# A change to a kernel

A Trainium2 kernel in raw Bass. Each change is traced through the code before it is run; then its result is given, and at the end why.

## The inputs

From the reference program:

~~~python
kernel_name = 'mk_vit_tower_cls_d1_tok_img1024_r4_ad4f4f'
~~~

The reference program's inputs, by name, type and shape:

~~~text
x: float32 [32, 64, 256, 4]
cls_tok: float32 [1, 1, 256]
L0_tok_Wq_w: float32 [64, 64]
L0_tok_Wq_b: float32 [64]
L0_tok_Wk_w: float32 [64, 64]
L0_tok_Wk_b: float32 [64]
L0_tok_Wv_w: float32 [64, 64]
L0_tok_Wv_b: float32 [64]
L0_tok_w_bias: float32 [256, 256]
L0_tok_out_w: float32 [256, 256]
L0_tok_out_b: float32 [256]
L0_tok_ln_g: float32 [256]
L0_tok_ln_b: float32 [256]
L0_tok_local_mask: bool [256, 256]
L0_attn_basis_q: float32 [32, 256]
L0_attn_phase_q: float32 [256, 32]
L0_attn_amp_q: float32 [256, 32]
L0_attn_basis_k: float32 [32, 256]
L0_attn_phase_k: float32 [256, 32]
L0_attn_amp_k: float32 [256, 32]
L0_attn_basis_v: float32 [32, 256]
L0_attn_phase_v: float32 [256, 32]
L0_attn_amp_v: float32 [256, 32]
L0_attn_basis_o: float32 [32, 256]
L0_attn_phase_o: float32 [256, 32]
L0_attn_amp_o: float32 [256, 32]
L0_ffn_w12: float32 [8, 512, 256]
L0_ffn_w3: float32 [8, 256, 256]
L0_ffn_shared_w1: float32 [1024, 256]
L0_ffn_shared_w2: float32 [1024, 256]
L0_ffn_shared_w3: float32 [256, 1024]
L0_ffn_router_w: float32 [8, 256]
L0_ffn_expert_bias: float32 [8]
~~~

## The kernel

This version passes the check below. Parts that the changes do not touch are left out, as marked.

~~~python
from contextlib import ExitStack
import numpy as np
import concourse.bass as bass
from concourse import mybir
F32 = mybir.dt.float32
F32R = mybir.dt.float32r
U8 = mybir.dt.uint8
ALU = mybir.AluOpType
ACT = mybir.ActivationFunctionType
AX_X = mybir.AxisListType.X
B, C, L, H = 32, 64, 256, 4
D = C * H
P = 128
LT = L // P
FT = D // P
# ... lines 16 to 24 left out
N = L + 1
CLS = L
NE = 8
UH = 256
NS = 1024 // UH
NU = NS + NE
EPS = 1e-5
TWO_PI_1 = 6.28125
TWO_PI_2 = float(np.float32(0.0019350051879882812))
TWO_PI_3 = float(2 * np.pi - TWO_PI_1 - TWO_PI_2)
ROUND = 12582912.0
def build(nc, a, out):
    with ExitStack() as whole:
        def sem(name):
            return whole.enter_context(nc.semaphore(name))
        hscr = nc.dram_tensor("hscr", [B + 1, P, LT, D], F32, kind="Internal").ap()
        mv3 = whole.enter_context(nc.sbuf_tensor("mv3", [P, (B + 1) * LT, 2], F32))
        rs3 = whole.enter_context(nc.sbuf_tensor("rs3", [P, (B + 1) * LT], F32))
        eye = whole.enter_context(nc.sbuf_tensor("eye", [P, P], F32))
        mhalf = whole.enter_context(nc.sbuf_tensor("mhalf", [P, 2], F32))
        ps = whole.enter_context(nc.psum_tensor("ps", [P, 8, 512], F32))
# ... lines 46 to 52 stand in the diff
    pT = sb("pT", [P, NH, LT, N])
    spare = pT[:].rearrange("p h t l -> p (h t l)")
    at = [0]
    def temp(*shape):
        at[0] += int(np.prod(shape))
        assert at[0] <= NH * LT * N
        names = "abc"[:len(shape)]
        return spare[:, at[0] - int(np.prod(shape)):at[0]].rearrange(
            "p (%s) -> p %s" % (" ".join(names), " ".join(names)), **dict(zip(names, shape)))
    wbT, mskf = temp(LT, L), temp(LT, L)
    phs, amp, tr, tn = temp(D), temp(D), temp(D), temp(D)
    selw = temp(4, 4, P)
    bdf = temp(2, FT, P)
# ... lines 66 to 121 left out
    negc_ok, x_rows = sem("negc_ok"), sem("x_rows")
# ... lines 123 to 134 left out
    (c_load, c_set, d_step, half_ok, mask_ok, wb_ok, ew_ok, arg_ok, cos_ok, w_ok, clsvar_ok, clsrs_ok, clsz_ok, clsT_ps,
     clsT_ok, clsr_ps, clsr_ok, clsqkv_ps, spread_ok) = (
        sem(x) for x in ("c_load", "c_set", "d_step", "half_ok", "mask_ok", "wb_ok", "ew_ok", "arg_ok", "cos_ok", "w_ok",
                         "clsvar_ok", "clsrs_ok", "clsz_ok", "clsT_ps", "clsT_ok", "clsr_ps", "clsr_ok", "clsqkv_ps",
                         "spread_ok"))
    x_in, h2_out = sem("x_in"), sem("h2_out")
    q_ps, kv_ps, ek_ok, tq_ok, ekv_ok, sum_ps = (sem(x) for x in ("q_ps", "kv_ps", "ek_ok", "tq_ok", "ekv_ok", "sum_ps"))
    y_step, y_ok, h_ps, ln1, hn_ok, h_st, ln2, z_ok, zt_ps, zt_ok = (
        sem(x) for x in ("y_step", "y_ok", "h_ps", "ln1", "hn_ok", "h_st", "ln2", "z_ok", "zt_ps", "zt_ok"))
    p1, p2, hg_ok = sem("p1"), sem("p2"), sem("hg_ok")
    r_ps, r_ok, qk_ps, v_ps, v_ok, hi_ok, lo_ok, rep_ps, rep_ok, repd_ok = (
        sem(x) for x in ("r_ps", "r_ok", "qk_ps", "v_ps", "v_ok", "hi_ok", "lo_ok", "rep_ps", "rep_ok", "repd_ok"))
    negm_in = sem("negm_in")
    mx_ps, mx_ok, mt_ps, negm_ok = (sem(x) for x in ("mx_ps", "mx_ok", "mt_ps", "negm_ok"))
    pcr_ok, pc_ok = sem("pcr_ok"), sem("pc_ok")
    s_ps, s_ok, pv_ps, og_ok, ot_ps, rc_ok, on_ok, onT_ps, onT_ok, ro_ps, ro_ok, o_ps, h2_ok, ln3, clso_ok = (
        sem(x) for x in ("s_ps", "s_ok", "pv_ps", "og_ok", "ot_ps", "rc_ok", "on_ok", "onT_ps", "onT_ok",
# ... lines 152 to 161 left out
    def later(i):
        return not isinstance(i, int) or i > 0
# ... lines 164 to 184 left out
    def _(sp):
# ... lines 186 to 188 left out
        sp.dma_start(hscr[B], h2[:]).then_inc(h2_out, 16)
        def step(b, p):
            if has(b + 3):
                if later(b + 3):
                    sp.wait_ge(h_ps, b + 3)
                sp.dma_start(xs[0:C, :], a["x"][bass.ds(b + 3, 1)].rearrange("n c l h -> (n c) (l h)")).then_inc(x_in, 16)
            if has(b - 1):
                sp.wait_ge(h2_ok, b)
                sp.dma_start(hscr[bass.ds(b - 1, 1)].rearrange("n p t d -> p (n t) d"), h2[:]).then_inc(h2_out, 16)
            if has(b + 1):
                sp.wait_ge(negm_ok, b + 2)
                for k in range(2):
                    row = SLOT2 * k + STACKED
                    sp.dma_start(q2[(p + 1) % 2][row:row + 1, :, :].bitcast(F32),
                                 negr[(p + 1) % 2][k:NH:2, :].bitcast(F32)).then_inc(negm_in, 16)
        steps_of(sp, step)
        sp.wait_ge(h2_ok, B + 1)
        sp.dma_start(hscr[B], h2[:]).then_inc(h2_out, 16)
        sp.wait_ge(h2_out, 16 * (B + 2))
    @block.tensor
    def _(pe):
# ... lines 210 to 243 left out
        def turn(j):
            pe.wait_ge(z_ok, j + 1)
            for f in range(FT):
                for t in range(LT):
                    last = pe.transpose(ps[:, 2, f * L + t * P:f * L + (t + 1) * P], z[:, t, f * P:(f + 1) * P], eye[:])
            last.then_inc(zt_ps, 1)
# ... lines 250 to 280 left out
        def cls_tiles(m, p):
            if later(m):
                pe.wait_ge(negm_ok, m)
            for n, (hi, lo) in enumerate(((khi, klo), (qhi, qlo))):
                mm = [(x, y, f) for x, y in ((bdh, hi), (bdh, lo), (bdl, hi)) for f in range(FT)]
# ... lines 286 to 542 left out
    def _(dve):
# ... lines 544 to 592 left out
        def low(j, p, n):
            dve.wait_ge(hi_ok, 2 * j + n + 1)
            hi, lo = ((qhi, qlo), (khi, klo))[n]
            dve.tensor_tensor(lo[p % 2][:, :, 0:N], ps[:, 2:4, 0:N], hi[p % 2][:, :, 0:N], ALU.subtract).then_inc(lo_ok, 1)
# ... lines 597 to 599 left out
        def cls_tiles(m, p):
            dve.wait_ge(mx_ps, m * MXN + 1)
            dve.tensor_reduce(negc[:], ps[0:NH, 0, 0:N], AX_X, ALU.max, negate=True).then_inc(negc_ok, 1)
            dve.wait_ge(negc_ok, m + 1)
            dve.tensor_copy(negr[p % 2][0:NH, CLS:N], negc[:]).then_inc(mx_ok, 1)
# ... lines 605 to 607 left out
            dve.tensor_copy(pcr[p % 2][:], ps[0:NH, 1, 0:N]).then_inc(mx_ok, 1)
        def maxima(m, n):
            dve.wait_ge(mx_ps, m * MXN + n + 3)
            t, h = n // NH, n % NH
            dve.tensor_reduce(mx[:, t, h:h + 1], ps[:, n % 2, 0:N], AX_X, ALU.max, negate=True).then_inc(mx_ok, 1)
        def cls_shift(m, p):
            dve.wait_ge(negm_ok, m + 1)
            dve.tensor_tensor(pcr[p % 2][:], pcr[p % 2][:], negr[p % 2][0:NH, 0:N], ALU.add).then_inc(pcr_ok, 1)
        def normalise(b, t):
# ... lines 617 to 620 left out
            dve.tensor_tensor(on[:, t, :].rearrange("p (h d) -> p h d", d=HD), o[:, :, 0:HD],
                              rc[:, t * NH:(t + 1) * NH].rearrange("p (x o) -> p x o", o=1).broadcast_to([P, NH, HD]),
                              ALU.mult).then_inc(on_ok, 1)
            if t == LT - 1:
                dve.tensor_copy(clso[:, :, bass.ds(b, 1)], og[:, :, CLS:N]).then_inc(clso_ok, 1)
        def residual(b, p):
# ... lines 627 to 629 left out
            dve.tensor_tensor(flat(h2), bank(7), flat(hres[p % U]), ALU.add).then_inc(h2_ok, 1)
# ... lines 631 to 641 left out
        def step(b, p):
            for n in range(NH):
                if has(b + 1):
                    for i in range(mx_upto[n], mx_upto[n + 1]):
                        maxima(b + 1, i)
                if has(b + 2) and n == 4:
                    low(b + 2, p + 2, 1)
                if n == 0 and has(b + 2):
                    attn_norm(b + 2, p + 2)
                if n < LAG and n % 2 == 1 and has(b + 1):
                    take_stack(b + 1, p + 1, RN - LAG + n)
                if n > LAG and n % 2 == 1 and has(b + 2):
                    take_stack(b + 2, p + 2, n - LAG)
                if has(b - 1):
                    if n in (1, 2):
                        normalise(b - 1, n - 1)
                    if n == 5:
                        residual(b - 1, p - 1)
                    if n == 6:
                        ffn_stats(b - 1)
                if has(b + 1) and n == 14:
                    cls_shift(b + 1, p + 1)
                if has(b + 2) and n == 2:
                    low(b + 2, p + 2, 0)
                if has(b + 2) and n == 15:
                    cls_tiles(b + 2, p + 2)
                if has(b + 3):
                    if n in (5, 6):
                        mixer_ekv(b + 3, n - 5)
                    if n in (7, 8):
                        mixer_inverse(b + 3, n - 7)
                    if n == 9:
                        mixer_y(b + 3)
                    if n == 11:
                        mixer_stats(b + 3)
                    if n == 12:
                        mixer_norm(b + 3)
                    if n == 14:
                        attn_stats(b + 3, p + 3)
# ... lines 681 to 714 left out
        dve.tensor_scalar(tn[:], W[:], -1.0, float(np.pi / 2), ALU.mult, ALU.add).then_inc(arg_ok, 1)
        chain(dve.bn_stats(clsst[:], clsr[:]))
        chain(dve.bn_aggr(clsmv[:], clsst[:]))
        dve.tensor_scalar(clsrs[:], clsmv[:, 1:2], EPS, None, ALU.add).then_inc(clsvar_ok, 1)
        dve.wait_ge(clsrs_ok, 1)
        dve.tensor_scalar(clsz[:], clsr[:], clsmv[:, 0:1], clsrs[:], ALU.subtract, ALU.mult).then_inc(clsz_ok, 1)
# ... lines 721 to 728 left out
        dve.tensor_copy(rbc[:], rT[:, CLS:N].broadcast_to([3 * HARM, NH])).then_inc(clsr_ok, 1)
# ... lines 730 to 738 left out
        dve.tensor_tensor(vbd[:, :, 0:HD], ps[0:NH, 3, 0:D].rearrange("p (h d) -> p h d", d=HD),
                          vbdm[:].rearrange("p (h d) -> p h d", d=HD), ALU.mult).then_inc(spread_ok, 1)
# ... lines 741 to 745 left out
        dve.tensor_tensor(on[0:B, 0, :].rearrange("p (h d) -> p h d", d=HD), o[:, :, 0:HD],
                          rc[0:B, 0:NH].rearrange("p (x o) -> p x o", o=1).broadcast_to([B, NH, HD]),
                          ALU.mult).then_inc(on_ok, 1)
# ... lines 749 to 752 left out
        dve.tensor_tensor(h2[0:B, 0, :], ps[0:B, 7, 0:D], cls32[0:B, :], ALU.add).then_inc(h2_ok, 1)
# ... lines 754 to 756 left out
        dve.bn_aggr(mv3[:, B * LT, :], st3[:, 0, :]).then_inc(ln3, 1)
        dve.wait_ge(ln3, 5 * B + 2)
        dve.tensor_scalar(rs3[:], mv3[:, :, 1], EPS, None, ALU.add).then_inc(ln3, 1)
    @block.gpsimd
    def _(pool):
        flat = lambda t: t[:].rearrange("p t d -> p (t d)")
        def mixer_affine(b, p):
# ... lines 764 to 766 left out
            pool.tensor_tensor(flat(hn), flat(hn), lng[:], ALU.mult).then_inc(hg_ok, 1)
            pool.wait_ge(hg_ok, b + 1)
            if not isinstance(b, int) or b >= U:
                pool.wait_ge(h2_ok, b - U + 1)
            pool.tensor_tensor(flat(hres[p % U]), flat(hn), lnb[:], ALU.add).then_inc(h_st, 1)
            pool.wait_ge(ln2, b * 5 + 5)
            pool.tensor_tensor(rs2[:], rs2[:], mhalf[:], ALU.pow).then_inc(p2, 1)
        pool.wait_ge(mask_ok, 1)
        pool.wait_ge(c_load, LOADED)
        pool.tensor_tensor(wbT[:], wbT[:], mskf[:], ALU.mult).then_inc(wb_ok, 1)
        pool.wait_ge(half_ok, 1)
        pool.wait_ge(clsvar_ok, 1)
        pool.tensor_tensor(clsrs[:], clsrs[:], mhalf[0:1, 0:1], ALU.pow).then_inc(clsrs_ok, 1)
        for b in range(U):
            mixer_affine(b, b)
        with pool.Fori(0, B // U - 1) as i:
            for p in range(U):
# ... lines 784 to 790 stand in the diff
    K = B + 1
    TOP = 2
    REG = K * L + P
    NT = (TOP * K * L + NE * (P - 1)) // P + 1
    assert NT % 2 == 0
    UW = FT * 2 * UH + 2 * D
# ... lines 797 to 804 stand in the diff
    ebias = sb("ebias", [P, ONE])
    before = sb("before", [P, ONE, NE])
    earlierf = sb("earlierf", [P, P])
    earlier = sb("earlier", [P, P], F32R)
    ones = sb("ones", [P, P], F32R)
    region = sb("region", [P, ONE])
    rowid = sb("rowid", [P, 1])
    tileid = sb("tileid", [1, NT])
    hb = [sb("hb%d" % p, [P, LT, D]) for p in range(2)]
    z3 = [sb("z3_%d" % p, [P, LT, D]) for p in range(3)]
    zhi = [sb("zhi%d" % p, [P, FT, L], F32R) for p in range(2)]
    zlo = [sb("zlo%d" % p, [P, FT, L], F32R) for p in range(2)]
    sil = sb("sil", [P, 2, 2 * L])
    uu = sb("uu", [P, 3, 2 * L])
    raw2 = sb("raw2", [P, UW])
    RAW = 2
    raw = [uu[:].rearrange("p a b -> p (a b)"), raw2[:]]
# ... lines 822 to 828 stand in the diff
    gt = sb("gt", [P, ONE, NE])
    eq = sb("eq", [P, ONE, NE])
    rank = sb("rank", [P, ONE])
    gate = sb("gate", [P, ONE])
    mask = sb("mask", [P, ONE], F32R)
    filled = sb("filled", [P, ONE])
    slot = sb("slot", [P, ONE])
    smax = sb("smax", [P, LT])
    ssum = sb("ssum", [P, LT])
    hit = sb("hit", [P, TOP, ONE])
    two = sb("two", [P, LT, TOP])
    idx = [sb("idx%d" % p, [P, LT * TOP], I32) for p in range(3)]
    slots = sb("slots", [P, K * LT * TOP])
# ... lines 842 to 849 stand in the diff
    rows = sb("rows", [1, NT], I32)
    units = sb("units", [1, NT], I32)
    turns = sb("turns", [1, NT], I32)
    count = sb("count", [P, NE])
    ntile = sb("ntile", [P, NE])
    upto = sb("upto", [P, NE])
    ti = sb("list_ti", [1, NT])
    te = sb("list_te", [1, NT])
    tp = sb("list_tp", [1, NT])
    tq = sb("list_tq", [1, NT])
    mark = sb("mark", [P, 1])
    w_hi, w_lo, b_load, r_hi, r_lo = (sem(x) for x in ("w_hi", "w_lo", "b_load", "r_hi", "r_lo"))
    w_in = [sem("w_in0"), sem("w_in1")]
    hb_in, z3_ok, zt3_ps, zhi_ok, zlo_ok, lg_ps, th_ok, gt_step, gate_ok, pos_ps, rt_step, idx_ok, base_ok, kept = (
        sem(x) for x in ("hb_in", "z3_ok", "zt3_ps", "zhi_ok", "zlo_ok", "lg_ps", "th_ok", "gt_step", "gate_ok",
                         "pos_ps", "rt_step", "idx_ok", "base_ok", "kept"))
    zs_out = [sem("zs_out%d" % p) for p in range(3)]
    seen, tail_ok = sem("seen"), sem("tail_ok")
    tail_out, tab_step, tab_ok = sem("tail_out"), sem("tab_step"), sem("tab_ok")
    GS = 6
    consts = [(rwr, a["routerT"]), (ebias, a["ebias"]), (before, a["before"]), (earlierf, a["earlier"]),
              (region, a["region"]), (rowid, a["rowid"]), (tileid, a["tileid"])]
    def later(k):
        return not isinstance(k, int) or k > 0
    def norm(dve, k, h, z, done):
        for t in range(LT):
            c = k * LT + t
            mean = mv3[:, bass.ds(c, 1), 0:1].rearrange("p t m -> p (t m)")
            root = rs3[:, bass.ds(c, 1)]
            last = dve.tensor_scalar(z[:, t, :], h[:, t, :], mean, root, ALU.subtract, ALU.mult)
        last.then_inc(done, 1)
    with nc.Block() as block:
        @block.sync
        def _(sp):
            for dst, src in consts:
                sp.dma_start(dst[:], src).then_inc(b_load, 16)
            sp.dma_start(hb[0][:], hscr[0]).then_inc(hb_in, 16)
            sp.wait_ge(z3_ok, 1)
            sp.dma_start(hb[0][:], hscr[1]).then_inc(hb_in, 16)
            for u in range(NU):
# ... lines 890 to 893 left out
                sp.dma_start(hb[0][:], hscr[u + 2]).then_inc(hb_in, 16)
            with sp.Fori(NU + 2, K) as k:
                sp.wait_ge(z3_ok, k)
                sp.dma_start(hb[0][:], hscr[bass.ds(k, 1)].rearrange("n p t d -> p (n t) d")).then_inc(hb_in, 16)
# ... lines 898 to 910 left out
        def _(pe):
            def turn(k, p):
                pe.wait_ge(z3_ok, k + 1)
                if later(k):
                    pe.wait_ge(zlo_ok, k)
                for f in range(FT):
                    for t in range(LT):
                        last = pe.transpose(ps[:, 0, f * L + t * P:f * L + (t + 1) * P], z3[p][:, t, f * P:(f + 1) * P],
                                            eye[:])
                last.then_inc(zt3_ps, 1)
            def router(k):
# ... lines 922 to 925 left out
                for t in range(LT):
                    mm = [(z_, w_, f) for z_, w_ in ((zhi[0], rwh), (zlo[0], rwh), (zhi[0], rwl)) for f in range(FT)]
# ... lines 928 to 941 left out
            def step(k, p, n):
                if not last_(k, 1):
                    turn(k + 1, (p + 1) % 3)
                counts(k)
                if not last_(k, 1):
                    router(k + 1)
# ... lines 948 to 953 left out
        def _(act):
            def prepare(k):
                act.wait_ge(zt3_ps, k + 1)
                act.activation(zhi[0][:].rearrange("p f l -> p (f l)"), ps[:, 0, :], ACT.Copy).then_inc(zhi_ok, 1)
# ... lines 958 to 961 left out
            def step(k, p, n):
                if first(k, NU):
                    act.wait_ge(w_in[k % RAW], 16 * (k // RAW) + 16)
                    act.activation(whi[:, k, :], raw[k % RAW], ACT.Copy).then_inc(w_hi, 1)
                if not last_(k, 1):
                    prepare(k + 1)
            act.wait_ge(b_load, 16 * len(consts))
            act.activation(rwh[:].rearrange("p f e -> p (f e)"), rwr[:], ACT.Copy).then_inc(r_hi, 1)
# ... lines 970 to 972 left out
        def _(dve):
            def scores(k):
                dve.wait_ge(th_ok, k + 1)
                dve.tensor_scalar(sc[:], th[:], 0.5, 0.5, ALU.mult, ALU.add).then_inc(gt_step, 1)
                dve.wait_ge(gt_step, k * GS + 1)
                dve.tensor_tensor(key[:], sc[:], ebias[:], ALU.add).then_inc(gt_step, 1)
# ... lines 979 to 988 left out
                dve.tensor_tensor(f(eq), f(eq), f(before), ALU.mult).then_inc(gt_step, 1)
                dve.wait_ge(gt_step, k * GS + 4)
                dve.tensor_tensor(f(gt), f(gt), f(eq), ALU.add).then_inc(gt_step, 1)
                dve.wait_ge(gt_step, k * GS + 5)
                dve.tensor_reduce(rank[:], gt[:], AX_X, ALU.add).then_inc(gt_step, 1)
# ... lines 994 to 997 left out
            def places(k, p, n):
                dve.wait_ge(pos_ps, k + 1)
                dve.tensor_tensor(slot[:], ps[:, 2, 0:ONE], filled[:], ALU.add).then_inc(rt_step, 1)
                dve.wait_ge(rt_step, k * RS + 1)
                dve.tensor_tensor(filled[:].rearrange("p (t e) -> p t e", t=LT),
                                  ps[:, 2, ONE:ONE + NE].rearrange("p (o e) -> p o e", o=1).broadcast_to([P, LT, NE]),
                                  filled[:].rearrange("p (t e) -> p t e", t=LT), ALU.add).then_inc(base_ok, 1)
                dve.tensor_tensor(slot[:], slot[:], mask[:].bitcast(F32), ALU.mult).then_inc(rt_step, 1)
# ... lines 1006 to 1008 left out
                dve.tensor_reduce(ssum[:], by_t(slot[:]), AX_X, ALU.add).then_inc(rt_step, 1)
                dve.wait_ge(rt_step, k * RS + 3)
                dve.tensor_copy(two[:, :, 0], smax[:])
                dve.tensor_tensor(two[:, :, 1], ssum[:], smax[:], ALU.subtract).then_inc(rt_step, 1)
# ... lines 1013 to 1021 left out
                dve.tensor_scalar(idx[p][:], two[:].rearrange("p t c -> p (t c)"), 1.0, None,
                                  ALU.subtract).then_inc(idx_ok, 1)
# ... lines 1024 to 1028 left out
                dve.tensor_copy(slots[:, bass.ds(k * LT * TOP, LT * TOP)], idx[p][:]).then_inc(kept, 1)
# ... lines 1030 to 1034 left out
                dve.tensor_copy(gates[:, bass.ds(k * LT * TOP, LT * TOP)], gnow[:]).then_inc(kept, 1)
# ... lines 1036 to 1039 left out
            def step(k, p, n):
                scores(k)
                if not last_(k, 1):
                    low(k + 1)
                places(k, p, n)
                if not last_(k, 2):
                    if not first(k, 1):
                        dve.wait_ge(zs_out[(p + 2) % 3], 64 * n + (64 if p > 0 else 0))
                    dve.wait_ge(hb_in, k * 16 + 48)
                    norm(dve, k + 2, hb[0], z3[(p + 2) % 3], z3_ok)
# ... lines 1050 to 1095 left out
            at = lambda j: te[:, j:NT - 3 + j]
# ... lines 1097 to 1113 left out
        def _(pool):
            def step(k, p, n):
                if first(k, NU):
                    pool.wait_ge(w_hi, k + 1)
                    pool.tensor_tensor(wlo[:, k, :], raw[k % RAW], whi[:, k, :], ALU.subtract).then_inc(w_lo, 1)
                pool.wait_ge(idx_ok, k + 1)
                pool.tensor_tensor(mark[:], rowid[:], rowid[:], ALU.add).then_inc(seen, 1)
                for t in range(LT):
                    for c in range(TOP):
                        at = t * TOP + c
                        pool.indirect_dma_start(zs, bass.IndirectOffsetOnAxis(idx[p][:, at:at + 1], 0), z3[p][:, t, :],
                                                None).then_inc(zs_out[p], 16)
# ... lines 1126 to 1131 left out
            for p in range(3):
                pool.wait_ge(zs_out[p], 64 * (K // 3))
    z_in, y_out = [sem("z_in0"), sem("z_in1")], [sem("y_out0"), sem("y_out1")]
    xt_ps, xhi_ok, xlo_ok, x12_ps, xs_ok, xu_ok, xh_ps, xhh_ok, xhl_ok, xy_ps, xy_ok = (
        sem(x) for x in ("xt_ps", "xhi_ok", "xlo_ok", "x12_ps", "xs_ok", "xu_ok", "xh_ps", "xhh_ok", "xhl_ok",
                         "xy_ps", "xy_ok"))
    with nc.Block() as block:
# ... lines 1139 to 1153 left out
        def _(sp):
            def load(i, p):
                row = sp.value_load(rows[0:1, bass.ds(i, 1)], min_val=0, max_val=NE * REG - P)
                sp.dma_start(zin(p), zs[bass.ds(row, P), :]).then_inc(z_in[p % 2], 16)
            def step(i, p):
                if valid(i + 3):
                    sp.wait_ge(xt_ps, i + 2)
                    load(i + 3, p + 3)
                if valid(i - 2):
                    sp.wait_ge(xy_ok, i - 1)
                    sp.dma_start(ys[bass.ds((i - 2) * P, P), :], ysb(p)).then_inc(y_out[p % 2], 16)
# ... lines 1165 to 1176 left out
        def _(pe):
            def unit_of(i):
                return pe.value_load(units[0:1, i:i + 1], min_val=NS, max_val=NU - 1) if valid(i) else None
            def step(i, p, unit_in, unit_out):
# ... lines 1181 to 1188 left out
                if valid(i - 2):
# ... lines 1190 to 1193 left out
                    mm = [(h_, w_, c) for h_, w_ in ((hhi, whi), (hlo, whi), (hhi, wlo)) for c in range(2)]
                    for n, (h_, w_, c) in enumerate(mm):
                        at = FT * 2 * UH + c * D
# ... lines 1197 to 1208 left out
                if valid(i):
# ... lines 1210 to 1213 left out
                    mm = [(z_, w_, f) for z_, w_ in ((zhi, whi), (zlo, whi), (zhi, wlo)) for f in range(FT)]
# ... lines 1215 to 1221 left out
            with pe.Fori(0, (NT - 4) // 2) as i:
                code = pe.value_load(turns[0:1, bass.ds(2 * i + 3, 1)], min_val=0, max_val=NU ** 4 - 1)
                u = [(code // NU ** n) % NU for n in range(4)]
# ... lines 1225 to 1229 left out
        def _(act):
            def step(i, p):
                q = (p + 1) % 2
                if valid(i + 1):
                    act.wait_ge(xt_ps, i + 2)
                    if not isinstance(i, int) or i + 1 >= 2:
                        act.wait_ge(x12_ps, i)
                    act.activation(zhi[q][:, 0, :], ps[:, q, 0:D], ACT.Copy).then_inc(xhi_ok, 1)
                if valid(i - 2):
                    act.wait_ge(xy_ps, i - 1)
                    if not isinstance(i, int) or i - 2 >= 2:
                        act.wait_ge(y_out[p], 8 * (i - 2 - p))
                        act.wait_ge(xhl_ok, i - 3)
                    act.activation(ysb(p), ps[:, 6 + p, 0:D], ACT.Copy).then_inc(xy_ok, 1)
                if valid(i - 1):
                    act.wait_ge(xh_ps, i)
                    if not isinstance(i, int) or i - 1 >= 2:
                        act.wait_ge(xy_ps, i - 2)
                    act.activation(hhi[:, q, 0:UH], ps[:, 4 + q, 0:UH], ACT.Copy).then_inc(xhh_ok, 1)
                if valid(i):
                    act.wait_ge(x12_ps, i + 1)
                    if not isinstance(i, int) or i >= 2:
                        act.wait_ge(xu_ok, i - 1)
                    act.activation(xsil(p), ps[:, 2 + p, 0:UH], ACT.Silu).then_inc(xs_ok, 1)
            tiles(act, step)
        @block.vector
        def _(dve):
            def step(i, p):
                q = (p + 1) % 2
                if valid(i + 1):
                    dve.wait_ge(xhi_ok, i + 2)
                    dve.tensor_tensor(zlo[q][:, 0, :], ps[:, q, 0:D], zhi[q][:, 0, :], ALU.subtract).then_inc(xlo_ok, 1)
                if valid(i - 1):
                    dve.wait_ge(xhh_ok, i)
                    dve.tensor_tensor(hlo[:, q, 0:UH], ps[:, 4 + q, 0:UH], hhi[:, q, 0:UH],
                                      ALU.subtract).then_inc(xhl_ok, 1)
                if valid(i):
                    dve.wait_ge(xs_ok, i + 1)
                    if not isinstance(i, int) or i >= 2:
# ... lines 1269 to 1443 stand in the diff
    t = {k[3:]: np.asarray(v) for k, v in i.items() if k.startswith("L0_")}
    o = {"x": f(i["x"])}
    tiles = lambda m: f(m.reshape(-1, P, m.shape[1]).transpose(1, 0, 2))
    wkv = z(P, 2 * C)
    wkv[:C, :C], wkv[:C, C:] = t["tok_Wk_w"].T, t["tok_Wv_w"].T
    wkv[C, :C], wkv[C, C:] = t["tok_Wk_b"], t["tok_Wv_b"]
    o["wkv"] = wkv
    o["wq"] = f(np.concatenate([t["tok_Wq_w"].T, t["tok_Wq_b"][None], z(P - C - 1, C)]))
    o["idn"] = f(np.concatenate([np.tile(np.eye(C, dtype=np.float32), (1, H)), t["tok_out_b"][None], z(P - C - 1, D)]))
    o["wbT"] = tiles(t["tok_w_bias"].T)
    o["mskT"] = tiles(t["tok_local_mask"].T)
    o["outw"] = tiles(t["tok_out_w"])
    o["lng"] = f(np.tile(t["tok_ln_g"][None], (P, LT)))
    o["lnb"] = f(np.tile(t["tok_ln_b"][None], (P, LT)))
    o["basT"] = tiles(np.concatenate([t["attn_basis_" + n].T for n in "qkv"], axis=1))
    o["basoT"] = tiles(t["attn_basis_o"].T)
    for name, src in (("phs", "phase"), ("amp", "amp")):
        o[name] = f(np.concatenate([t[f"attn_{src}_{n}"].T for n in "qkvo"]))
    heads = np.arange(NH)
    sel = z(P, 4, 4, P)
    for kind, places in enumerate(((0, 1), (2,), (0, 2), (1,))):
        for g in range(4):
            for j in range(2):
                for place in places:
                    to = SLOT2 * j + HD * place
                    sel[(2 * g + j) * HD:(2 * g + j + 1) * HD, kind, g, to:to + HD] = np.eye(HD)
# ... lines 1470 to 1473 left out
    o["eye"] = np.eye(P, dtype=np.float32)
# ... lines 1475 to 1478 left out
    wu = z(NU, P, FT * 2 * UH + 2 * D)
    for u in range(NU):
        if u < NS:
            r = slice(u * UH, (u + 1) * UH)
            w_in, w_out = np.concatenate([sw[0][r], sw[1][r]]), sw[2][:, r]
        else:
            w_in, w_out = t["ffn_w12"][u - NS], t["ffn_w3"][u - NS]
        wu[u, :, :FT * 2 * UH] = tiles(w_in.T).reshape(P, -1)
        wu[u, :, FT * 2 * UH:] = tiles(w_out.T).reshape(P, -1)
# ... lines 1488 to 1491 left out
    o["before"] = f(np.tile((e[None] < e[:, None]).astype(np.float32)[None], (P, LT, 1)))
# ... lines 1493 to 1511 left out
~~~

## The check

Each version is built for the chip and then run in the instruction-level simulator with its race detector on. The run must end, and the outputs must be finite and agree with the reference within bounds. A version can fail by a data race, a semaphore race, a deadlock, NaN or inf, wrong values, a read of memory that it has not written, or a refusal by the build. The simulator fills memory that was never written with NaN and refuses most reads of bytes that still belong to an earlier tile.

## Change 1, to the kernel above

~~~diff
--- before.py
+++ after.py
@@ -46,7 +46,16 @@
         with ExitStack() as ctx:
             stage_a(nc, ctx, sem, a, hscr, mv3, rs3, eye, mhalf, ps)
         with ExitStack() as ctx:
-            stage_b(nc, ctx, sem, a, out, hscr, mv3, rs3, eye, ps)
+            def sb(name, shape, dt=F32):
+                return ctx.enter_context(nc.sbuf_tensor(name, shape, dt))
+            whi = sb("whi", [P, NU, FT * 2 * UH + 2 * D], F32R)
+            wlo = sb("wlo", [P, NU, FT * 2 * UH + 2 * D], F32R)
+            idxs = sb("idxs", [P, (B + 1) * LT * 2], mybir.dt.int32)
+            gates = sb("gates", [P, (B + 1) * LT * 2])
+            with ExitStack() as inner:
+                ys = stage_b(nc, inner, sem, a, hscr, mv3, rs3, eye, ps, whi, wlo, idxs, gates)
+            with ExitStack() as inner:
+                shared_and_combine(nc, inner, sem, out, hscr, mv3, rs3, eye, ps, ys, whi, wlo, idxs, gates)
 def stage_a(nc, ctx, sem, a, hscr, mv3, rs3, eye, mhalf, ps):
     def sb(name, shape, dt=F32):
         return ctx.enter_context(nc.sbuf_tensor(name, shape, dt))
@@ -784,7 +793,7 @@
                 mixer_affine(U * i + U + p, p)
         pool.wait_ge(ln3, 5 * B + 3)
         pool.tensor_tensor(rs3[:], rs3[:], mh65[:], ALU.pow)
-def stage_b(nc, ctx, sem, a, out, hscr, mv3, rs3, eye, ps):
+def stage_b(nc, ctx, sem, a, hscr, mv3, rs3, eye, ps, whi, wlo, idxs, gates):
     def sb(name, shape, dt=F32):
         return ctx.enter_context(nc.sbuf_tensor(name, shape, dt))
     I32 = mybir.dt.int32
@@ -797,8 +806,6 @@
     ONE = LT * NE
     zs = nc.dram_tensor("zs", [NE * REG, D], F32, kind="Internal").ap()
     ys = nc.dram_tensor("ys", [NT * P, D], F32, kind="Internal").ap()
-    whi = sb("whi", [P, NU, UW], F32R)
-    wlo = sb("wlo", [P, NU, UW], F32R)
     rwr = sb("rwr", [P, FT * NE])
     rwh = sb("rwh", [P, FT, NE], F32R)
     rwl = sb("rwl", [P, FT, NE], F32R)
@@ -822,7 +829,6 @@
     assert UW == 3 * 2 * L
     hhi = sb("hhi", [P, 2, 2 * L], F32R)
     hlo = sb("hlo", [P, 2, 2 * L], F32R)
-    acc = sb("acc", [P, LT, D])
     th = sb("th", [P, ONE])
     sc = sb("sc", [P, ONE])
     key = sb("key", [P, ONE])
@@ -842,8 +848,6 @@
     offset = sb("offset", [P, K * LT * TOP])
     moved = sb("moved", [P, K * LT * TOP])
     shift = sb("shift", [P, NE])
-    idxs = sb("idxs", [P, K * LT * TOP], I32)
-    gates = sb("gates", [P, K * LT * TOP])
     gnow = sb("gnow", [P, LT * TOP])
     tail = sb("tail", [P, NE], I32)
     tailf = sb("tailf", [P, NE])
@@ -1269,175 +1273,233 @@
                         dve.wait_ge(xh_ps, i - 1)
                     dve.tensor_tensor(xu(p), ps[:, 2 + p, UH:2 * UH], xsil(p), ALU.mult).then_inc(xu_ok, 1)
             tiles(dve, step)
+    return ys
+def shared_and_combine(nc, ctx, sem, out, hscr, mv3, rs3, eye, ps, ys, whi, wlo, idxs, gates):
+    def sb(name, shape, dt=F32):
+        return ctx.enter_context(nc.sbuf_tensor(name, shape, dt))
+    I32 = mybir.dt.int32
+    K = B + 1
+    TOP = 2
+    PAIR = 2
+    T = PAIR * LT
+    W_ = PAIR * L
+    NPAIR = K // PAIR
+    HALF = UH // P
+    NC = NS * HALF
+    AN = 1 + TOP
+    assert HALF * P == UH and K == PAIR * NPAIR + 1 and NPAIR % 2 == 0
+    hbp = [sb("hbp%d" % p, [P, T, D]) for p in range(2)]
+    zp = sb("zp", [P, T, D])
+    zph = [sb("zph%d" % p, [P, FT, W_], F32R) for p in range(2)]
+    zpl = [sb("zpl%d" % p, [P, FT, W_], F32R) for p in range(2)]
+    silp = sb("silp", [P, 2, W_])
+    uup = sb("uup", [P, 2, W_])
+    hph = sb("hph", [P, 2, W_], F32R)
+    hpl = sb("hpl", [P, 2, W_], F32R)
+    accp = sb("accp", [P, T, D])
+    yg = sb("yg", [P, T, TOP, D])
+    idxp = sb("idxp", [P, T * TOP], I32)
+    gatep = sb("gatep", [P, T * TOP])
+    seenp = sb("seenp", [P, 1])
     hb3_in = [sem("hb3_in0"), sem("hb3_in1")]
     z_ok3, t3_ps, hi3_ok, lo3_ok, hid_ps, sil_ok, uu_ok, hhi_ok, hlo_ok, out_ps, acc_ok, out_d = (
         sem(x) for x in ("z_ok3", "t3_ps", "hi3_ok", "lo3_ok", "hid_ps", "sil_ok", "uu_ok", "hhi_ok", "hlo_ok",
                          "out_ps", "acc_ok", "out_d"))
     idx3_ok, y_in, seen3 = sem("idx3_ok"), sem("y_in"), sem("seen3")
-    AN = 1 + TOP
-    yg = raw2[:, 0:LT * TOP * D].rearrange("p (t c d) -> p t c d", t=LT, c=TOP)
+    def later(j):
+        return not isinstance(j, int) or j > 0
+    def blocks_of(j):
+        return PAIR if not isinstance(j, int) or j < NPAIR else 1
+    def more(j, m=1):
+        return not isinstance(j, int) or j + m <= NPAIR
     with nc.Block() as block:
-        def blocks3(eng, blk):
-            blk(0, 0)
-            with eng.Fori(0, (K - 3) // 2) as i:
-                blk(2 * i + 1, 1)
-                blk(2 * i + 2, 0)
-            for k in range(K - 2, K):
-                blk(k, k % 2)
+        def pairs(eng, pair, ahead=0):
+            rounds = (NPAIR - 2 - ahead) // 2
+            pair(0, 0)
+            with eng.Fori(0, rounds) as i:
+                pair(2 * i + 1, 1)
+                pair(2 * i + 2, 0)
+            for j in range(2 * rounds + 1, NPAIR + 1):
+                pair(j, j % 2)
         @block.sync
         def _(sp):
-            def step(k, p):
-                if not isinstance(k, int) or k < K - 2:
-                    sp.wait_ge(acc_ok, k * AN + 1)
-                    sp.dma_start(hb[p][:], hscr[bass.ds(k + 2, 1)].rearrange("n p t d -> p (n t) d")).then_inc(hb3_in[p], 16)
-                sp.wait_ge(acc_ok, k * AN + AN)
-                if not isinstance(k, int) or k < K - 1:
-                    sp.dma_start(out[bass.ds(k, 1), 1:N, :].rearrange("n (t p) d -> p (n t) d", p=P),
-                                 acc[:]).then_inc(out_d, 16)
+            def load(j, p):
+                nb = blocks_of(j)
+                sp.dma_start(hbp[p][:, 0:nb * LT, :].rearrange("p (n t) d -> p n (t d)", n=nb),
+                             hscr[bass.ds(PAIR * j, nb)].rearrange("n p t d -> p n (t d)")).then_inc(hb3_in[p], 16)
+            def pair(j, p):
+                if more(j, 2):
+                    sp.wait_ge(acc_ok, j * AN + 1)
+                    load(j + 2, p)
+                sp.wait_ge(acc_ok, j * AN + AN)
+                if more(j):
+                    for n in range(PAIR):
+                        sp.dma_start(out[bass.ds(PAIR * j + n, 1), 1:N, :].rearrange("n (t p) d -> p (n t) d", p=P),
+                                     accp[:, n * LT:(n + 1) * LT, :]).then_inc(out_d, 16)
             for p in range(2):
-                sp.dma_start(hb[p][:], hscr[p]).then_inc(hb3_in[p], 16)
-            blocks3(sp, step)
-            sp.dma_start(out[:, 0, :], acc[0:B, 0, :]).then_inc(out_d, 16)
+                load(p, p)
+            pairs(sp, pair, 2)
+            sp.dma_start(out[:, 0, :], accp[0:B, 0, :]).then_inc(out_d, 16)
             sp.wait_ge(out_d, 16 * K)
         @block.tensor
         def _(pe):
-            def turn(k):
-                pe.wait_ge(z_ok3, k + 1)
-                if later(k):
-                    pe.wait_ge(lo3_ok, k)
+            def turn(j):
+                pe.wait_ge(z_ok3, j + 1)
+                if later(j):
+                    pe.wait_ge(lo3_ok, j)
                 for f in range(FT):
-                    for t in range(LT):
-                        last = pe.transpose(ps[:, 6, f * L + t * P:f * L + (t + 1) * P], z3[0][:, t, f * P:(f + 1) * P],
-                                            eye[:])
+                    for t in range(blocks_of(j) * LT):
+                        last = pe.transpose(ps[:, 6 + f, t * P:(t + 1) * P], zp[:, t, f * P:(f + 1) * P], eye[:])
                 last.then_inc(t3_ps, 1)
-            def hidden(k, p, u):
-                if u == 0:
-                    pe.wait_ge(hi3_ok, k + 1)
-                    pe.wait_ge(lo3_ok, k + 1)
-                if u >= 2 or later(k):
-                    pe.wait_ge(uu_ok, k * NS + u - 1)
-                for c in range(2):
-                    for m in range(2):
-                        mm = [(w_, z_, f) for w_, z_ in ((whi, zhi[p]), (wlo, zhi[p]), (whi, zlo[p])) for f in range(FT)]
-                        for n, (w_, z_, f) in enumerate(mm):
-                            at = f * 2 * UH + m * UH + c * P
-                            last = pe.matmul(ps[:, 2 * (u % 2) + c, m * L:(m + 1) * L], w_[:, u, at:at + P], z_[:, f, :],
-                                             start=(n == 0), stop=(n == len(mm) - 1))
+            def hidden(j, p, cu):
+                u, c = cu // HALF, cu % HALF
+                w = blocks_of(j) * L
+                if cu == 0:
+                    pe.wait_ge(hi3_ok, j + 1)
+                    pe.wait_ge(lo3_ok, j + 1)
+                if cu >= 2 or later(j):
+                    pe.wait_ge(uu_ok, j * NC + cu - 1)
+                for m in range(2):
+                    mm = [(w_, z_, f) for w_, z_ in ((whi, zph[p]), (wlo, zph[p]), (whi, zpl[p])) for f in range(FT)]
+                    for n, (w_, z_, f) in enumerate(mm):
+                        at = f * 2 * UH + m * UH + c * P
+                        last = pe.matmul(ps[:, 2 * (cu % 2) + m, 0:w], w_[:, u, at:at + P], z_[:, f, 0:w],
+                                         start=(n == 0), stop=(n == len(mm) - 1))
                 last.then_inc(hid_ps, 1)
-            def output(k, u):
-                pe.wait_ge(hhi_ok, k * NS + u + 1)
-                pe.wait_ge(hlo_ok, k * NS + u + 1)
-                if u == 0 and later(k):
-                    pe.wait_ge(acc_ok, k * AN - AN + 1)
-                for t in range(LT):
-                    mm = [(h_, w_, c) for h_, w_ in ((hhi, whi), (hlo, whi), (hhi, wlo)) for c in range(2)]
-                    for n, (h_, w_, c) in enumerate(mm):
-                        at = FT * 2 * UH + c * D
-                        last = pe.matmul(ps[:, 4, t * D:(t + 1) * D], h_[:, u % 2, c * L + t * P:c * L + (t + 1) * P],
-                                         w_[:, u, at:at + D], start=(n == 0 and u == 0 and t == 0),
-                                         stop=(n == len(mm) - 1 and u == NS - 1), skip_group_check=True)
+            def output(j, cu):
+                u, c = cu // HALF, cu % HALF
+                pe.wait_ge(hhi_ok, j * NC + cu + 1)
+                pe.wait_ge(hlo_ok, j * NC + cu + 1)
+                if cu == 0 and later(j):
+                    pe.wait_ge(acc_ok, j * AN - AN + 1)
+                at = FT * 2 * UH + c * D
+                for t in range(blocks_of(j) * LT):
+                    mm = ((hph, whi), (hpl, whi), (hph, wlo))
+                    for n, (h_, w_) in enumerate(mm):
+                        last = pe.matmul(ps[:, 4 + t // 2, (t % 2) * D:(t % 2 + 1) * D],
+                                         h_[:, cu % 2, t * P:(t + 1) * P], w_[:, u, at:at + D],
+                                         start=(n == 0 and cu == 0 and t % 2 == 0),
+                                         stop=(n == len(mm) - 1 and cu == NC - 1), skip_group_check=True)
                 last.then_inc(out_ps, 1)
-            def blk(k, p):
-                nxt = not isinstance(k, int) or k < K - 1
-                for u in range(NS):
-                    hidden(k, p, u)
-                    if u >= 1:
-                        output(k, u - 1)
-                    elif later(k):
-                        output(k - 1, NS - 1)
-                    if u == 2 and nxt:
-                        turn(k + 1)
+            def pair(j, p):
+                for cu in range(NC):
+                    hidden(j, p, cu)
+                    if cu >= 1:
+                        output(j, cu - 1)
+                    elif later(j):
+                        output(j - 1, NC - 1)
+                    if cu == 4 and more(j):
+                        turn(j + 1)
             turn(0)
-            blocks3(pe, blk)
-            output(K - 1, NS - 1)
+            pairs(pe, pair)
+            output(NPAIR, NC - 1)
         @block.scalar
         def _(act):
-            def silu(k, u):
-                act.wait_ge(hid_ps, k * NS + u + 1)
-                if u >= 2 or later(k):
-                    act.wait_ge(uu_ok, k * NS + u - 1)
-                act.activation(sil[:, u % 2, :].rearrange("p (c l) -> p c l", c=2),
-                               ps[:, 2 * (u % 2):2 * (u % 2) + 2, 0:L], ACT.Silu).then_inc(sil_ok, 1)
-            def head(k, u):
-                act.wait_ge(uu_ok, k * NS + u + 1)
-                if u >= 2 or later(k):
-                    act.wait_ge(out_ps, k * NS + u - 1)
-                act.activation(hhi[:, u % 2, :], uu[:, u % 2, :], ACT.Copy).then_inc(hhi_ok, 1)
-            def z_high(k, p):
-                act.wait_ge(t3_ps, k + 1)
-                act.activation(zhi[p][:].rearrange("p f l -> p (f l)"), ps[:, 6, :], ACT.Copy).then_inc(hi3_ok, 1)
-            def blk(k, p):
-                nxt = not isinstance(k, int) or k < K - 1
-                for u in range(NS):
-                    silu(k, u)
-                    head(k, u)
-                    if u == 2 and nxt:
-                        z_high(k + 1, 1 - p)
+            def silu(j, cu):
+                w = blocks_of(j) * L
+                act.wait_ge(hid_ps, j * NC + cu + 1)
+                if cu >= 2 or later(j):
+                    act.wait_ge(uu_ok, j * NC + cu - 1)
+                act.activation(silp[:, cu % 2, 0:w], ps[:, 2 * (cu % 2), 0:w], ACT.Silu).then_inc(sil_ok, 1)
+            def head(j, cu):
+                w = blocks_of(j) * L
+                act.wait_ge(uu_ok, j * NC + cu + 1)
+                if cu >= 2 or later(j):
+                    act.wait_ge(out_ps, j * NC + cu - 1)
+                act.activation(hph[:, cu % 2, 0:w], uup[:, cu % 2, 0:w], ACT.Copy).then_inc(hhi_ok, 1)
+            def z_high(j, p):
+                w = blocks_of(j) * L
+                act.wait_ge(t3_ps, j + 1)
+                act.activation(zph[p][:, :, 0:w], ps[:, 6:8, 0:w], ACT.Copy).then_inc(hi3_ok, 1)
+            def pair(j, p):
+                for cu in range(NC):
+                    silu(j, cu)
+                    head(j, cu)
+                    if cu == 4 and more(j):
+                        z_high(j + 1, 1 - p)
             z_high(0, 0)
-            blocks3(act, blk)
+            pairs(act, pair)
         @block.vector
         def _(dve):
-            def z_low(k, p):
-                dve.wait_ge(hi3_ok, k + 1)
-                dve.tensor_tensor(zlo[p][:].rearrange("p f l -> p (f l)"), ps[:, 6, :],
-                                  zhi[p][:].rearrange("p f l -> p (f l)"), ALU.subtract).then_inc(lo3_ok, 1)
-            def product(k, u):
-                dve.wait_ge(sil_ok, k * NS + u + 1)
-                dve.tensor_tensor(uu[:, u % 2, :].rearrange("p (c l) -> p c l", c=2),
-                                  ps[:, 2 * (u % 2):2 * (u % 2) + 2, L:2 * L],
-                                  sil[:, u % 2, :].rearrange("p (c l) -> p c l", c=2), ALU.mult).then_inc(uu_ok, 1)
-            def split(k, u):
-                dve.wait_ge(hhi_ok, k * NS + u + 1)
-                dve.tensor_tensor(hlo[:, u % 2, :], uu[:, u % 2, :], hhi[:, u % 2, :], ALU.subtract).then_inc(hlo_ok, 1)
-            def pick(k):
-                if later(k):
-                    dve.wait_ge(y_in, 64 * k)
-                    dve.wait_ge(seen3, k)
-                dve.tensor_copy(idx[0][:], idxs[:, bass.ds(k * LT * TOP, LT * TOP)]).then_inc(idx3_ok, 1)
-            def gather(k, p):
-                dve.wait_ge(out_ps, k * NS + NS)
-                fl = lambda t: t[:].rearrange("p t d -> p (t d)")
-                if later(k):
-                    dve.wait_ge(out_d, 16 * k)
-                dve.tensor_copy(gnow[:], gates[:, bass.ds(k * LT * TOP, LT * TOP)])
-                dve.tensor_tensor(fl(acc), ps[:, 4, :], fl(hb[p]), ALU.add).then_inc(acc_ok, 1)
-                dve.wait_ge(y_in, 64 * k + 64)
+            def norm_pair(j, p):
+                dve.wait_ge(hb3_in[p], 8 * (j - p) + 16)
+                for t in range(blocks_of(j) * LT):
+                    c = j * T + t
+                    mean = mv3[:, bass.ds(c, 1), 0:1].rearrange("p t m -> p (t m)")
+                    last = dve.tensor_scalar(zp[:, t, :], hbp[p][:, t, :], mean, rs3[:, bass.ds(c, 1)],
+                                             ALU.subtract, ALU.mult)
+                last.then_inc(z_ok3, 1)
+            def z_low(j, p):
+                w = blocks_of(j) * L
+                dve.wait_ge(hi3_ok, j + 1)
+                dve.tensor_tensor(zpl[p][:, :, 0:w], ps[:, 6:8, 0:w], zph[p][:, :, 0:w],
+                                  ALU.subtract).then_inc(lo3_ok, 1)
+            def product(j, cu):
+                w = blocks_of(j) * L
+                dve.wait_ge(sil_ok, j * NC + cu + 1)
+                dve.tensor_tensor(uup[:, cu % 2, 0:w], ps[:, 2 * (cu % 2) + 1, 0:w], silp[:, cu % 2, 0:w],
+                                  ALU.mult).then_inc(uu_ok, 1)
+            def split(j, cu):
+                w = blocks_of(j) * L
+                dve.wait_ge(hhi_ok, j * NC + cu + 1)
+                dve.tensor_tensor(hpl[:, cu % 2, 0:w], uup[:, cu % 2, 0:w], hph[:, cu % 2, 0:w],
+                                  ALU.subtract).then_inc(hlo_ok, 1)
+            def pick(j):
+                w = blocks_of(j) * LT * TOP
+                if later(j):
+                    dve.wait_ge(y_in, 16 * T * TOP * j)
+                    dve.wait_ge(seen3, j)
+                    dve.wait_ge(acc_ok, AN * j)
+                dve.tensor_copy(gatep[:, 0:w], gates[:, bass.ds(j * T * TOP, w)])
+                dve.tensor_copy(idxp[:, 0:w], idxs[:, bass.ds(j * T * TOP, w)]).then_inc(idx3_ok, 1)
+            def combine(j, p):
+                nb = blocks_of(j)
+                dve.wait_ge(out_ps, j * NC + NC)
+                if later(j):
+                    dve.wait_ge(out_d, 16 * PAIR * j)
+                dve.tensor_tensor(accp[:, 0:nb * LT, :].rearrange("p (b t) d -> p b (t d)", b=nb), ps[:, 4:4 + nb, :],
+                                  hbp[p][:, 0:nb * LT, :].rearrange("p (b t) d -> p b (t d)", b=nb),
+                                  ALU.add).then_inc(acc_ok, 1)
+                dve.wait_ge(y_in, 16 * TOP * LT * (PAIR * j + nb))
                 for c in range(TOP):
-                    dve.wait_ge(acc_ok, k * AN + c + 1)
-                    for t in range(LT):
-                        last = dve.scalar_tensor_tensor(out=acc[:, t, :], in0=yg[:, t, c, :],
-                                                        scalar=gnow[:, c * LT + t:c * LT + t + 1], in1=acc[:, t, :],
-                                                        op0=ALU.mult, op1=ALU.add)
+                    dve.wait_ge(acc_ok, j * AN + c + 1)
+                    for n in range(nb):
+                        for t in range(LT):
+                            at = n * LT * TOP + c * LT + t
+                            last = dve.scalar_tensor_tensor(out=accp[:, n * LT + t, :], in0=yg[:, n * LT + t, c, :],
+                                                            scalar=gatep[:, at:at + 1], in1=accp[:, n * LT + t, :],
+                                                            op0=ALU.mult, op1=ALU.add)
                     last.then_inc(acc_ok, 1)
-            def blk(k, p):
-                nxt = not isinstance(k, int) or k < K - 1
-                for u in range(NS):
-                    product(k, u)
-                    split(k, u)
-                    if u == 0 and later(k):
-                        gather(k - 1, 1 - p)
-                        pick(k)
-                    if u == 1 and nxt:
-                        dve.wait_ge(hb3_in[1 - p], 8 * (k + p) + 16)
-                        norm(dve, k + 1, hb[1 - p], z3[0], z_ok3)
-                    if u == 2 and nxt:
-                        z_low(k + 1, 1 - p)
-            dve.wait_ge(hb3_in[0], 16)
-            norm(dve, 0, hb[0], z3[0], z_ok3)
+            def pair(j, p):
+                for cu in range(NC):
+                    product(j, cu)
+                    split(j, cu)
+                    if cu == 0 and later(j):
+                        combine(j - 1, 1 - p)
+                        pick(j)
+                    if cu == 2 and more(j):
+                        norm_pair(j + 1, 1 - p)
+                    if cu == 4 and more(j):
+                        z_low(j + 1, 1 - p)
+            norm_pair(0, 0)
             pick(0)
             z_low(0, 0)
-            blocks3(dve, blk)
-            gather(K - 1, (K - 1) % 2)
+            pairs(dve, pair)
+            combine(NPAIR, NPAIR % 2)
         @block.gpsimd
         def _(pool):
-            with pool.Fori(0, K) as k:
-                pool.wait_ge(idx3_ok, k + 1)
-                pool.tensor_tensor(mark[:], rowid[:], rowid[:], ALU.add).then_inc(seen3, 1)
-                for t in range(LT):
-                    for c in range(TOP):
-                        at = t * TOP + c
-                        pool.indirect_dma_start(yg[:, t, c, :], None, ys,
-                                                bass.IndirectOffsetOnAxis(idx[0][:, at:at + 1], 0)).then_inc(y_in, 16)
+            def fetch(j):
+                pool.wait_ge(idx3_ok, j + 1)
+                pool.tensor_tensor(seenp[:], rs3[:, 0:1], rs3[:, 0:1], ALU.add).then_inc(seen3, 1)
+                for n in range(blocks_of(j)):
+                    for t in range(LT):
+                        for c in range(TOP):
+                            at = n * LT * TOP + t * TOP + c
+                            pool.indirect_dma_start(yg[:, n * LT + t, c, :], None, ys,
+                                                    bass.IndirectOffsetOnAxis(idxp[:, at:at + 1], 0)).then_inc(y_in, 16)
+            with pool.Fori(0, NPAIR) as j:
+                fetch(j)
+            fetch(NPAIR)
 def layout(i):
     f = lambda x: np.ascontiguousarray(x)
     z = lambda *s: np.zeros(s, np.float32)
~~~

### Trace

**Step 1, hunks in order.**
- `build`: `whi`, `wlo`, `idxs`, `gates` move to an outer context; `stage_b` runs in an inner one, then `shared_and_combine` in another.
- `stage_b`: new signature, drops its own `whi`, `wlo`, `acc`, `idxs`, `gates`, and returns `ys`.
- The last phase becomes a function over pairs of blocks. New buffers: `hbp`, `zp`, `zph`, `zpl`, `silp`, `uup`, `hph`, `hpl`, `accp`, `yg`, `idxp`, `gatep`, `seenp`.
- PSUM: hidden in banks 0–3, output in 4–5, transposes in 6–7. Semaphore names are those of the old phase, and counts go per pair and half unit.

**Step 2, constants and space.** NS=4, NE=8, NU=12, FT=2, UW=1536, K=33, NPAIR=16, T=4, W_=512, HALF=2, NC=8, AN=3; the assert holds.
Outer bytes per partition: `whi`+`wlo` 147456, `idxs`+`gates` 1056, `mv3`/`rs3`/`eye`/`mhalf` 1312, together 149824.
New phase: `hbp` 8192, `zp` 4096, `zph` and `zpl` 16384, `silp`/`uup`/`hph`/`hpl` 16384, `accp` 4096, `yg` 8192, small ones 68, together 57412.
The total is 207236, against about 208 KiB from the Trainium skill's SBUF page. It fits by about 5,600 bytes. `stage_b` itself shrinks by `acc`.

**Step 3, moved names.** `whi`, `wlo`, `idxs` and `gates` reach `stage_b` as parameters under the names its lines use, and outlive its inner context. Shapes agree: `FT * 2 * UH + 2 * D` is UW, and `(B + 1) * LT * 2` is K*LT*TOP. `ys` is a DRAM view, so closing the inner stack does not remove it. Any use of `acc` in left-out stage-b lines cannot be seen.

**Step 4, loop walk.** With ahead=0, rounds=7: `pair(0,0)`, then j=1..14, then 15 and 16 as ints. Does a symbolic j+1 ever hit the single-block tail? The largest is 15, a full pair; 16 arises only from int 15. For sync, ahead=2 gives rounds=6: j=1..12, so symbolic `load(j + 2)` ends at 14; int 14 gives `load(16)` with nb=1, and 15 and 16 load nothing. Parity p=j%2 holds throughout.

**Step 5, loads.** The wait is `8 * (j - p) + 16`. For j=0 it is 16, j=1 (p=1) 16, j=2 32, j=3 32, j=16 144, which is the ninth load of `hbp[0]`. Can two loads share one count? `load(j+2)` waits for `acc_ok` 3j+1, set by `combine(j)`, which follows `norm_pair(j)` on Vector; that already saw load j complete. The same wait covers both reads of `hbp[p]`. Both DMA sides are [128, nb, 512].

**Step 6, transposes.** `norm_pair(j+1)` overwrites `zp`; its last reader is `turn(j)`. Vector earlier passed `z_low(j)`, whose `hi3_ok` ≥ j+1 follows `t3_ps` from `turn(j)`. `turn(j+1)` overwrites banks 6–7 after `lo3_ok` ≥ j+1, so both readers of the previous values are done. `z_high(j+1)` overwrites `zph[1-p]`, last read by pair j-1's hidden matmuls; `t3_ps` ≥ j+2 comes from a later TensorE instruction, and the skill's TensorE page states that matmuls complete in program order. Column c=4j+t matches block 2j+t//2, row t%2.

**Step 7, hidden.** `ps[:, 2 * (cu % 2) + m, 0:w]` has one group per bank, at most 512 columns. At j=1, cu=0 the wait is `uu_ok` ≥ 7: products 0..6 are finished, including index 6, the previous user of banks 0–1; its product had waited for the Silu read of bank 0. Silu takes m=0 and product m=1, as before. No engine meets another in a bank.

**Step 8, double buffers.** `silp`: `silu` waits for product g-2. `uup`: product g follows `split` g-2 on Vector, which waited `hhi_ok` from head g-2. `hph`: head g waits `out_ps` ≥ g-1, so output g-2 is done, which itself waited for `hlo_ok` of split g-2. `hpl`: split g waits `hhi_ok` ≥ g+1, behind that same head. All closed.

**Step 9, output banks.** Could the second half-bank's values be lost? For cu=0, t=0 starts bank 4, t=1 does not; its bits are clear, so it overwrites. t=2 starts bank 5, t=3 likewise. The PSUM page names exactly this idiom for disjoint columns. `at = FT * 2 * UH + c * D` selects chunk c, matching partition chunk c of `hph`. Tail: t=0,1, bank 4 only, and `combine` reads `ps[:, 4:5, :]`. Output(j,0) waits for `acc_ok` 3j-2, the first increment of `combine(j-1)`; for j=16 that is 46 = 15*3+1.

**Step 10, cycle around combine.** Vector in pair j+1 runs product and split 0, then waits `out_ps` ≥ 8j+8. TensorE reaches output(j,7) right after hidden(j+1,0), needing `hhi_ok` and `hlo_ok` 8j+8, already given. Head(j+1,0) wants only `out_ps` 8j+7. TensorE's next block point, output(j+1,0), wants the `acc_ok` that `combine(j)` gives before its gather wait. No cycle. In the loop `combine(j-1)` with value 0 waits for `out_d` ≥ 0, which is met at once.

**Step 11, gathers.** `pick(j)` waits `y_in` 128j, `seen3` j, `acc_ok` 3j. So indices, gates and `yg` are free before `idx3_ok` lets `fetch(j)` write. `combine(j)` waits 64*(2j+nb): 128 at j=0, 2112 at j=16; issued in total 16*128+64=2112. Fetch j+1 is not issued before that wait is passed, so counts do not mix. `gatep` carries no increment of its own: is its read stale? The `idxp` copy follows it, then several other Vector instructions, and `combine(j)` reads it only after its own wait for `acc_ok` 3j+1, which a later Vector instruction raises. Index order t*TOP+c and gate order c*LT+t equal the removed lines, with n*4 added.

**Step 12, stores.** Each full pair issues two DMAs on `out_d`; `combine(j)` waits 32j, exactly all issued by then. At the end 16*32+16=528=16*K. The class rows use `accp[0:B, 0, :]` after `acc_ok` 51. Each `scalar_tensor_tensor` round waits for the previous round's increment.

**Step 13, first reads and operands.** Every slice 0:w read is written with the same w in that pair. GpSimd touches only SBUF (`rs3`, `seenp`). Vector instructions have at most one PSUM input, and all start at partition 0. `zph` and `zpl` come from two-bank reads of [128,2,w].

**Step 14, weighing.** No fault was followed to an end. The riskiest new access is the gather into the single `yg` while the previous pair may still be combining; `idx3_ok`, raised in `pick` after `dve.wait_ge(acc_ok, AN * j)`, closes it. Remaining doubt lies in left-out stage-b lines and the modest space margin. The forecast is a pass.

Verdict before the run: it passes the check (chance of passing: 87 in 100).

### Result

The version passed the check. It also gave the right result on a Trainium2 chip.

## Why change 1 passed

A near version failed with a data race:

~~~text
RaceCondition: Single-core race (core 0)
WRITE(gatep) without proper synchronization with prior op READ(gatep) which is DVE instruction #4146, but this WRITE is only synchronized with DVE instructions through #4145.
Prior Instruction I-12281 : DVE TensorScalarPtr wait:S[acc_ok]>=R[DVE_tmp_12278] out=[dt.float32@accp_set:[[1024, 128], [1, 256]]] in=[dt.float32@yg_set+256:[[2048, 128], [1, 256]], dt.float32@gatep_set+2:[[8, 128], [1, 1]], dt.float32@accp_set:[[1024, 128], [1, 256]]] op0=AluOpType.mult reverse0=False op1=AluOpType.add reverse1=False apply_transpose=False is_tensor_scalar_addr=False is_scalar_tensor_tensor=True is_tensor_tensor_scan=False negate_second_output=False 
[cut]
~~~

From that version to this one:

~~~diff
--- before.py
+++ after.py
@@ -1450,4 +1450,5 @@
                     dve.wait_ge(y_in, 16 * T * TOP * j)
                     dve.wait_ge(seen3, j)
+                    dve.wait_ge(acc_ok, AN * j)
                 dve.tensor_copy(gatep[:, 0:w], gates[:, bass.ds(j * T * TOP, w)])
                 dve.tensor_copy(idxp[:, 0:w], idxs[:, bass.ds(j * T * TOP, w)]).then_inc(idx3_ok, 1)
~~~

The weak place is the reuse of the single `gatep`. `combine(j-1)` reads it as the per-partition scalar of each `scalar_tensor_tensor`, and `pick(j)`, next on Vector, overwrites it with `dve.tensor_copy(gatep[:, 0:w], ...)`. Both run on one engine, and the checker does not take Vector program order as order.

`combine(j-1)` raises `acc_ok` three times, reaching 3j. `dve.wait_ge(acc_ok, AN * j)` with AN=3 therefore waits for the last multiply-add of the pair.

The near version lacks only that line. Its message names a write of `gatep` against a `TensorScalarPtr` reading `gatep_set+2` and `yg_set+256`: c=1, n=0, t=0, the first operation of the second round. That operation's own `acc_ok` wait covers the first round, so order reaches #4145 (likely that round's last operation) and not #4146. The waits left in `pick`, on `y_in` and `seen3`, count gathers and a GpSimd instruction, so they cover no second-round read.

The refill of `yg` by `fetch(j)` rests on `idx3_ok`, raised by a Vector copy issued after the reads in `combine(j-1)`.

The rule, that an earlier read on Vector needs proper synchronization (a wait or an explicit drain) before a same-engine overwrite, comes from the message. The Vector page measures only the read-after-write case.

The trace in hindsight. The forecast was right. Step 11 decided it, counting `acc_ok` 3j in `pick`, and step 14 named the line that the near version lacks.

Two steps contain false words, both harmless. Step 10: "wants only `out_ps` 8j+7"; `head` also waits for `uu_ok` 8j+9, which product(j+1,0) gives. Step 13: "GpSimd touches only SBUF"; its gathers also read `ys` in DRAM.

Step 8 rests the reuse of `uup` on Vector order. The semaphore chain is output g-2, which waits for `hlo_ok` g-1 and precedes hidden g on TensorE; product g follows through `hid_ps` and `sil_ok`.

The pass settles step 3's doubt about left-out uses of `acc`, and the space margin of step 2.

To carry over. When a phase is rewritten around one reused scalar or gather buffer, check that a semaphore wait or an explicit drain covering its last reader precedes the overwrite, even when reader and writer are on the same Vector queue.
